# A change to a kernel

A Trainium2 kernel in Tile for eight cores. Each change is traced through the code before it is run; then its result is given, and at the end why.

## The inputs

From the reference program:

~~~python
kernel_name = 'mk_adj_resnorm_d2_adj_r2_de5e19'
_drawn_inputs = setup_float32
def setup_float32(seed: int=0):
    np.random.seed(seed)
    _w = jnp.asarray
    def _rec_inputs():
        import jax
        import jax.numpy as jnp
        _gk = jax.random.key(0)
        x = -9.806e-05 + 1 * jax.random.normal(jax.random.fold_in(_gk, 1), (2048, 64), jnp.float32)
        _a = jax.random.bernoulli(jax.random.fold_in(_gk, 2), 0.000976562, (2048, 2048))
        _af = _a.astype(jnp.float32)
        adj = _af
        return (x, adj)
    x, adj = _rec_inputs()
    def _L0_gnn_setup():
        import jax, jax.numpy as jnp
        import numpy as np
        N, D_IN, D_OUT = (4096, 64, 64)
        MAX_NEIGH = 100
        DECAY = 0.5
        key = jax.random.key(0)
        k1, k2, k3, k4 = jax.random.split(key, 4)
        stdv = 1.0 / np.sqrt(D_OUT)
        inputs = {'input': jax.random.normal(k1, (N, D_IN), dtype=jnp.float32), 'adj': jax.random.randint(k2, (N, N), 0, 2).astype(jnp.float32), 'weight': jax.random.uniform(k3, (D_IN, D_OUT), minval=-stdv, maxval=stdv, dtype=jnp.float32), 'bias': jax.random.uniform(k4, (D_OUT,), minval=-stdv, maxval=stdv, dtype=jnp.float32)}
        return inputs
    _L0_gnn_all = _L0_gnn_setup()
    _L0_gnn_in = {k: v for k, v in _L0_gnn_all.items() if k in ('weight', 'bias')}
    del _L0_gnn_all
    def _L1_gnn_setup():
        import jax, jax.numpy as jnp
        import numpy as np
        N, D_IN, D_OUT = (8192, 64, 64)
        AVG_DEG = 32.0
        L2_EPS = 1e-12
        key = jax.random.key(0)
        kx, ka, kw, kb = jax.random.split(key, 4)
        X = jax.random.normal(kx, (N, D_IN), dtype=jnp.float32)
        adj = (jax.random.uniform(ka, (N, N)) < AVG_DEG / N).astype(jnp.float32)
        bound = 1.0 / np.sqrt(2 * D_IN)
        W = jax.random.uniform(kw, (2 * D_IN, D_OUT), dtype=jnp.float32, minval=-bound, maxval=bound)
        b = jax.random.uniform(kb, (D_OUT,), dtype=jnp.float32, minval=-bound, maxval=bound)
        return {'X': X, 'adj': adj, 'W': W, 'b': b}
    _L1_gnn_all = _L1_gnn_setup()
    _L1_gnn_in = {k: v for k, v in _L1_gnn_all.items() if k in ('W', 'b')}
    del _L1_gnn_all
    return {'x': x, 'adj': adj, 'L0_gnn_weight': _L0_gnn_in['weight'], 'L0_gnn_bias': _L0_gnn_in['bias'], 'L1_gnn_W': _L1_gnn_in['W'], 'L1_gnn_b': _L1_gnn_in['b']}
def setup_float32(seed=0):
    import zlib
    import numpy as np
    out = dict(_drawn_inputs(seed))
    spreads = {}
    factors = {'L1_gnn_b': 3.942}
    for name, (base, spread) in spreads.items():
        noise = np.random.default_rng([zlib.crc32(name.encode()), seed]).standard_normal(out[name].shape)
        drawn = base * np.exp(spread * noise) if base else spread * noise
        out[name] = jnp.asarray(drawn.astype(out[name].dtype))
    for name, factor in factors.items():
        out[name] = (out[name] * factor).astype(out[name].dtype)
    return out
def setup_inputs():
    return {k: jnp.asarray(v).astype(jnp.bfloat16) for k, v in setup_float32(0).items()}
~~~

## The kernel

This version passes the check below.

~~~python
from concourse import bass, mybir
BF = mybir.dt.bfloat16
F32 = mybir.dt.float32
I16 = mybir.dt.int16
ALU = mybir.AluOpType
ACT = mybir.ActivationFunctionType
def input_shard_spec():
    return {"adj": (("core_a", "core_b", "hbm"), None)}
def kernel(tc, ins, outs):
    nc = tc.nc
    x, adj, w0, b0 = ins["x"], ins["adj"], ins["L0_gnn_weight"], ins["L0_gnn_bias"]
    w1, b1 = ins["L1_gnn_W"], ins["L1_gnn_b"]
    out = outs[0]
    V, S, G, T = nc.vector, nc.scalar, nc.gpsimd, nc.tensor
    with tc.sbuf_pool(name="sb", bufs=1) as sb, tc.psum_pool(name="ps", bufs=1) as ps:
        a = sb.tile([128, 2, 2048], BF, name="a")
        adj_v = adj[:, :].rearrange("(t p) j -> p t j", p=128)
        for c in (3, 2, 1, 0):
            nc.sync.dma_start(out=a[:, :, c * 512:(c + 1) * 512], in_=adj_v[:, :, c * 512:(c + 1) * 512])
        xs = sb.tile([128, 16, 64], BF, name="xs")
        nc.scalar.dma_start(out=xs[:], in_=x[:, :].rearrange("(b p) d -> p b d", p=128))
        wc = sb.tile([64, 2, 64], BF, name="wc")
        nc.scalar.dma_start(out=wc[:, 0, :], in_=w1[64:128, :])
        nc.scalar.dma_start(out=wc[:, 1, :], in_=w1[0:64, :])
        w0s = sb.tile([64, 64], BF, name="w0s")
        nc.scalar.dma_start(out=w0s[:], in_=w0[:, :])
        b0c = sb.tile([64, 1], BF, name="b0c")
        nc.scalar.dma_start(out=b0c[:], in_=b0[:].unsqueeze(1))
        b1r = sb.tile([1, 64], BF, name="b1r")
        nc.scalar.dma_start(out=b1r[:], in_=b1[:].unsqueeze(0))
        xo = sb.tile([128, 2, 64], BF, name="xo")
        pid = nc.scalar.partition_id()
        nc.scalar.dma_start(out=xo[:], in_=x[bass.ds(pid * 256, 256), :].rearrange("(t p) d -> p t d", p=128))
        ident = sb.tile([128, 128], BF, name="ident")
        G.memset(ident[:], 0.0)
        G.affine_select(out=ident[:], in_=ident[:], compare_op=ALU.not_equal, fill=1.0, base=0,
                        pattern=[[-1, 128]], channel_multiplier=1)
        tri = sb.tile([128, 128], BF, name="tri")
        G.memset(tri[:], -128.0)
        G.affine_select(out=tri[:], in_=tri[:], compare_op=ALU.is_ge, fill=0.0, base=0,
                        pattern=[[-1, 128]], channel_multiplier=1)
        G.affine_select(out=tri[:], in_=tri[:], compare_op=ALU.not_equal, fill=12800.0, base=0,
                        pattern=[[-1, 128]], channel_multiplier=1)
        step = sb.tile([128, 160], BF, name="step")
        V.memset(step[:], 0.0)
        V.memset(step[:, 0:16], -128.0)
        sel = sb.tile([16, 16, 128], BF, name="sel")
        G.memset(sel[:], 0.0)
        G.affine_select(out=sel[:], in_=sel[:], compare_op=ALU.not_equal, fill=1.0, base=0,
                        pattern=[[-1, 16], [0, 128]], channel_multiplier=1)
        ones = sb.tile([128, 128], BF, name="ones")
        V.memset(ones[:], 1.0)
        eps64 = sb.tile([128, 1], F32, name="eps64")
        V.memset(eps64[:], 64e-5)
        eps1 = sb.tile([128, 1], F32, name="eps1")
        V.memset(eps1[:], 1e-5)
        rx = sb.tile([64, 192], BF, name="rx")
        G.memset(rx[:, 0:64], -1.0 / 64)
        G.affine_select(out=rx[:, 0:64], in_=rx[:, 0:64], compare_op=ALU.not_equal, fill=63.0 / 64, base=0,
                        pattern=[[-1, 64]], channel_multiplier=1)
        pw = ps.tile([64, 128], F32, name="pw", tag="misc")
        T.matmul(pw[:], lhsT=rx[:, 0:64], rhs=wc[:].rearrange("k a b -> k (a b)"), start=True, stop=True)
        V.tensor_copy(rx[:, 64:192], pw[:])
        pt = ps.tile([64, 64], BF, name="pt", tag="misc")
        T.transpose(pt[:], w0s[:], ident[0:64, 0:64])
        w0t = sb.tile([64, 64], BF, name="w0t")
        V.tensor_copy(w0t[:], pt[:])
        pg = ps.tile([64, 192], F32, name="pg", tag="misc")
        T.matmul(pg[:], lhsT=w0t[:], rhs=rx[:], start=True, stop=True)
        rg = sb.tile([64, 192], BF, name="rg")
        V.tensor_copy(rg[:], pg[:])
        pb = ps.tile([1, 192], F32, name="pb", tag="misc")
        T.matmul(pb[:], lhsT=b0c[:], rhs=rx[:], start=True, stop=True)
        rb = sb.tile([1, 192], BF, name="rb")
        V.tensor_copy(rb[:], pb[:])
        px = ps.tile([64, 2, 128], BF, name="px", tag="misc")
        for t in range(2):
            T.transpose(px[:, t, :], xo[:, t, :], ident[:])
        xt = sb.tile([64, 2, 128], BF, name="xt")
        V.tensor_copy(xt[:], px[:])
        at = sb.tile([128, 16, 256], BF, name="at")
        m = sb.tile([128, 16, 256], BF, name="m")
        w = sb.tile([128, 16, 256], I16, name="w")
        pS = ps.tile([128, 256], F32, name="pS")
        for c in (3, 2, 1, 0):
            pT = ps.tile([128, 4, 256], BF, name="pT", bufs=2)
            for k in range(4):
                b = 4 * c + k
                for t in range(2):
                    T.transpose(pT[:, k, t * 128:(t + 1) * 128], a[:, t, b * 128:(b + 1) * 128], ident[:])
            V.tensor_scalar(out=m[:, 4 * c:4 * c + 4, :], in0=pT[:], scalar1=0.0, scalar2=None, op0=ALU.not_equal)
            S.copy(out=at[:, 4 * c:4 * c + 4, :], in_=pT[:])
            for k in (3, 2, 1, 0):
                b = 4 * c + k
                T.matmul(pS[:], lhsT=step[:, 16 - b:16 - b + 128], rhs=m[:, b, :], start=(b == 15), stop=(k == 0), skip_group_check=True)
            s16 = sb.tile([16, 256], BF, name="s16", bufs=2)
            V.tensor_copy(s16[:], pS[0:16, :])
            for h in (1, 0):
                pv = ps.tile([128, 2, 256], F32, name="pv", bufs=2)
                for k in (1, 0):
                    b = 4 * c + 2 * h + k
                    T.matmul(pv[:, k, :], lhsT=tri[:], rhs=m[:, b, :], start=True, stop=False)
                    T.matmul(pv[:, k, :], lhsT=sel[:, b, :], rhs=s16[:], start=False, stop=True)
                b = 4 * c + 2 * h
                if h == 1:
                    S.activation(out=w[:, b:b + 2, :], in_=pv[:], func=ACT.Relu)
                else:
                    V.tensor_scalar(out=w[:, b:b + 2, :], in0=pv[:], scalar1=0.0, scalar2=None, op0=ALU.max)
        pG = ps.tile([64, 256], F32, name="pG")
        for b in range(15, -1, -1):
            T.matmul(pG[:], lhsT=xs[:, b, :], rhs=w[:, b, :].bitcast(BF), start=(b == 15), stop=(b == 0))
        gt = sb.tile([64, 2, 128], BF, name="gt")
        S.activation(out=gt[:].rearrange("k a b -> k (a b)"), in_=pG[:], func=ACT.Copy, scale=float(2 ** 27))
        U = ps.tile([128, 2, 192], F32, name="U", tag="misc")
        for t in range(2):
            T.matmul(U[:, t, :], lhsT=xt[:, t, :], rhs=rx[:], start=True, stop=False)
            T.matmul(U[:, t, :], lhsT=ones[0:1, :], rhs=rb[:], start=False, stop=False)
            T.matmul(U[:, t, :], lhsT=gt[:, t, :], rhs=rg[:], start=False, stop=True)
        junk = sb.tile([128, 2, 64], F32, name="junk")
        ss = sb.tile([128, 2], F32, name="ss")
        for t in range(2):
            S.activation(out=junk[:, t, :], in_=U[:, t, 0:64], func=ACT.Square, accum_out=ss[:, t:t + 1])
        r8 = sb.tile([128, 2], F32, name="r8")
        S.activation(out=r8[:], in_=ss[:], func=ACT.Sqrt, bias=eps64[:])
        V.reciprocal(r8[:], r8[:])
        mine = sb.tile([128, 2, 64], BF, name="mine")
        for t in range(2):
            V.tensor_scalar(out=mine[:, t, :], in0=U[:, t, 64:128], scalar1=r8[:, t:t + 1], scalar2=8.0,
                            op0=ALU.mult, op1=ALU.mult)
        every = sb.tile([128, 8, 128], BF, name="every")
        with tc.collective(replica_groups=[list(range(8))], shared_outs=[every[:]], sems=1) as cc:
            (recv,) = cc.sems
            cc.remote_dma_broadcast_einops(every[:], mine[:].rearrange("p a b -> p (a b)"), remote_sem=recv,
                                           repeat="R p f -> S p R f")
            cc.wait_inc(recv, 16, acquire=[every[:]])
        pD = ps.tile([128, 2], F32, name="pD", tag="pS")
        for t in range(2):
            for b in range(16):
                T.matmul(pD[:, t:t + 1], lhsT=at[:, b, t * 128:(t + 1) * 128], rhs=ones[:, 0:1],
                         start=(b == 0), stop=(b == 15))
        rdeg = sb.tile([128, 2], F32, name="rdeg")
        V.tensor_scalar(out=rdeg[:], in0=pD[:], scalar1=1.0, scalar2=1.0, op0=ALU.add, op1=ALU.max)
        V.reciprocal(rdeg[:], rdeg[:])
        pB = ps.tile([128, 64], F32, name="pB", tag="pG")
        T.matmul(pB[:], lhsT=ones[0:1, :], rhs=b1r[:], start=True, stop=True)
        x1 = sb.tile([128, 2, 64], F32, name="x1")
        Q = sb.tile([128, 2, 64], F32, name="Q")
        for t in range(2):
            V.tensor_scalar(out=x1[:, t, :], in0=U[:, t, 0:64], scalar1=r8[:, t:t + 1], scalar2=8.0,
                            op0=ALU.mult, op1=ALU.mult)
            V.tensor_scalar(out=Q[:, t, :], in0=U[:, t, 128:192], scalar1=r8[:, t:t + 1], scalar2=8.0,
                            op0=ALU.mult, op1=ALU.mult)
            V.tensor_tensor(out=Q[:, t, :], in0=Q[:, t, :], in1=pB[:], op=ALU.add)
            V.scalar_tensor_tensor(out=Q[:, t, :], in0=mine[:, t, :], scalar=rdeg[:, t:t + 1], in1=Q[:, t, :],
                                   op0=ALU.mult, op1=ALU.add)
        fin = sb.tile([128, 2, 64], BF, name="fin")
        for t in range(2):
            Z = ps.tile([128, 64], F32, name="Z", tag="pv", bufs=2)
            for b in range(16):
                T.matmul(Z[:], lhsT=at[:, b, t * 128:(t + 1) * 128],
                         rhs=every[:, b // 2, (b % 2) * 64:(b % 2) * 64 + 64], start=(b == 0), stop=(b == 15))
            z = sb.tile([128, 64], F32, name="z", bufs=2)
            V.scalar_tensor_tensor(out=z[:], in0=Z[:], scalar=rdeg[:, t:t + 1], in1=Q[:, t, :],
                                   op0=ALU.mult, op1=ALU.add)
            V.tensor_scalar(out=z[:], in0=z[:], scalar1=0.0, scalar2=None, op0=ALU.max)
            s2 = sb.tile([128, 1], F32, name="s2", bufs=2)
            j2 = sb.tile([128, 64], F32, name="j2", bufs=2)
            S.activation(out=j2[:], in_=z[:], func=ACT.Square, accum_out=s2[:])
            V.tensor_scalar(out=s2[:], in0=s2[:], scalar1=1e-24, scalar2=None, op0=ALU.max)
            S.activation(out=s2[:], in_=s2[:], func=ACT.Sqrt)
            V.reciprocal(s2[:], s2[:])
            u = sb.tile([128, 64], F32, name="u", bufs=2)
            V.scalar_tensor_tensor(out=u[:], in0=z[:], scalar=s2[:], in1=x1[:, t, :], op0=ALU.mult, op1=ALU.add)
            st = sb.tile([128, 6], F32, name="st", bufs=2)
            V.bn_stats(out=st[:], in_=u[:])
            mv = sb.tile([128, 2], F32, name="mv", bufs=2)
            V.bn_aggr(out=mv[:], in_=st[:])
            rs = sb.tile([128, 1], F32, name="rs", bufs=2)
            S.activation(out=rs[:], in_=mv[:, 1:2], func=ACT.Sqrt, bias=eps1[:])
            V.reciprocal(rs[:], rs[:])
            V.tensor_scalar(out=fin[:, t, :], in0=u[:], scalar1=mv[:, 0:1], scalar2=rs[:], op0=ALU.subtract,
                            op1=ALU.mult)
        full = sb.tile([128, 8, 128], BF, name="full")
        with tc.collective(replica_groups=[list(range(8))], shared_outs=[full[:]], sems=1) as cc:
            (recv,) = cc.sems
            cc.remote_dma_broadcast_einops(full[:], fin[:].rearrange("p a b -> p (a b)"), remote_sem=recv,
                                           repeat="R p f -> S p R f")
            cc.wait_inc(recv, 16, acquire=[full[:]])
        nc.sync.dma_start(out=out[:, :].rearrange("(r t p) d -> p r t d", r=8, p=128),
                          in_=full[:].rearrange("p r (t d) -> p r t d", t=2))
~~~

## The check

Each version is built for the chip and then run in the instruction-level simulator with its race detector on. The run must end, and the outputs must be finite and agree with the reference within bounds. A version can fail by a data race, a semaphore race, a deadlock, NaN or inf, wrong values, a read of memory that it has not written, or a refusal by the build. The simulator fills memory that was never written with NaN and refuses most reads of bytes that still belong to an earlier tile. Tile gives a tile its slot at its first write; tiles of one tag take their slots in the order in which the code first writes them, while other ready work may be reordered; a deadlock over slots is found when the kernel is built.

## Change 1, to the kernel above

~~~diff
--- before.py
+++ after.py
@@ -4,187 +4,251 @@
 I16 = mybir.dt.int16
 ALU = mybir.AluOpType
 ACT = mybir.ActivationFunctionType
+ENG = mybir.EngineType
 def input_shard_spec():
     return {"adj": (("core_a", "core_b", "hbm"), None)}
 def kernel(tc, ins, outs):
     nc = tc.nc
+    with tc.sbuf_pool(name="sb", bufs=1) as sb, tc.psum_pool(name="ps", bufs=1) as ps:
+        with tc.manual_schedule(engines={ENG.PE, ENG.Activation, ENG.DVE, ENG.SP}):
+            body(tc, nc, ins, outs, sb, ps)
+def body(tc, nc, ins, outs, sb, ps):
     x, adj, w0, b0 = ins["x"], ins["adj"], ins["L0_gnn_weight"], ins["L0_gnn_bias"]
     w1, b1 = ins["L1_gnn_W"], ins["L1_gnn_b"]
     out = outs[0]
     V, S, G, T = nc.vector, nc.scalar, nc.gpsimd, nc.tensor
-    with tc.sbuf_pool(name="sb", bufs=1) as sb, tc.psum_pool(name="ps", bufs=1) as ps:
-        a = sb.tile([128, 2, 2048], BF, name="a")
-        adj_v = adj[:, :].rearrange("(t p) j -> p t j", p=128)
-        for c in (3, 2, 1, 0):
-            nc.sync.dma_start(out=a[:, :, c * 512:(c + 1) * 512], in_=adj_v[:, :, c * 512:(c + 1) * 512])
-        xs = sb.tile([128, 16, 64], BF, name="xs")
-        nc.scalar.dma_start(out=xs[:], in_=x[:, :].rearrange("(b p) d -> p b d", p=128))
-        wc = sb.tile([64, 2, 64], BF, name="wc")
-        nc.scalar.dma_start(out=wc[:, 0, :], in_=w1[64:128, :])
-        nc.scalar.dma_start(out=wc[:, 1, :], in_=w1[0:64, :])
-        w0s = sb.tile([64, 64], BF, name="w0s")
-        nc.scalar.dma_start(out=w0s[:], in_=w0[:, :])
-        b0c = sb.tile([64, 1], BF, name="b0c")
-        nc.scalar.dma_start(out=b0c[:], in_=b0[:].unsqueeze(1))
-        b1r = sb.tile([1, 64], BF, name="b1r")
-        nc.scalar.dma_start(out=b1r[:], in_=b1[:].unsqueeze(0))
-        xo = sb.tile([128, 2, 64], BF, name="xo")
-        pid = nc.scalar.partition_id()
-        nc.scalar.dma_start(out=xo[:], in_=x[bass.ds(pid * 256, 256), :].rearrange("(t p) d -> p t d", p=128))
-        ident = sb.tile([128, 128], BF, name="ident")
-        G.memset(ident[:], 0.0)
-        G.affine_select(out=ident[:], in_=ident[:], compare_op=ALU.not_equal, fill=1.0, base=0,
-                        pattern=[[-1, 128]], channel_multiplier=1)
-        tri = sb.tile([128, 128], BF, name="tri")
-        G.memset(tri[:], -128.0)
-        G.affine_select(out=tri[:], in_=tri[:], compare_op=ALU.is_ge, fill=0.0, base=0,
-                        pattern=[[-1, 128]], channel_multiplier=1)
-        G.affine_select(out=tri[:], in_=tri[:], compare_op=ALU.not_equal, fill=12800.0, base=0,
-                        pattern=[[-1, 128]], channel_multiplier=1)
-        step = sb.tile([128, 160], BF, name="step")
-        V.memset(step[:], 0.0)
-        V.memset(step[:, 0:16], -128.0)
-        sel = sb.tile([16, 16, 128], BF, name="sel")
-        G.memset(sel[:], 0.0)
-        G.affine_select(out=sel[:], in_=sel[:], compare_op=ALU.not_equal, fill=1.0, base=0,
-                        pattern=[[-1, 16], [0, 128]], channel_multiplier=1)
-        ones = sb.tile([128, 128], BF, name="ones")
-        V.memset(ones[:], 1.0)
-        eps64 = sb.tile([128, 1], F32, name="eps64")
-        V.memset(eps64[:], 64e-5)
-        eps1 = sb.tile([128, 1], F32, name="eps1")
-        V.memset(eps1[:], 1e-5)
-        rx = sb.tile([64, 192], BF, name="rx")
-        G.memset(rx[:, 0:64], -1.0 / 64)
-        G.affine_select(out=rx[:, 0:64], in_=rx[:, 0:64], compare_op=ALU.not_equal, fill=63.0 / 64, base=0,
-                        pattern=[[-1, 64]], channel_multiplier=1)
-        pw = ps.tile([64, 128], F32, name="pw", tag="misc")
-        T.matmul(pw[:], lhsT=rx[:, 0:64], rhs=wc[:].rearrange("k a b -> k (a b)"), start=True, stop=True)
-        V.tensor_copy(rx[:, 64:192], pw[:])
-        pt = ps.tile([64, 64], BF, name="pt", tag="misc")
-        T.transpose(pt[:], w0s[:], ident[0:64, 0:64])
-        w0t = sb.tile([64, 64], BF, name="w0t")
-        V.tensor_copy(w0t[:], pt[:])
-        pg = ps.tile([64, 192], F32, name="pg", tag="misc")
-        T.matmul(pg[:], lhsT=w0t[:], rhs=rx[:], start=True, stop=True)
-        rg = sb.tile([64, 192], BF, name="rg")
-        V.tensor_copy(rg[:], pg[:])
-        pb = ps.tile([1, 192], F32, name="pb", tag="misc")
-        T.matmul(pb[:], lhsT=b0c[:], rhs=rx[:], start=True, stop=True)
-        rb = sb.tile([1, 192], BF, name="rb")
-        V.tensor_copy(rb[:], pb[:])
-        px = ps.tile([64, 2, 128], BF, name="px", tag="misc")
-        for t in range(2):
-            T.transpose(px[:, t, :], xo[:, t, :], ident[:])
-        xt = sb.tile([64, 2, 128], BF, name="xt")
-        V.tensor_copy(xt[:], px[:])
-        at = sb.tile([128, 16, 256], BF, name="at")
-        m = sb.tile([128, 16, 256], BF, name="m")
-        w = sb.tile([128, 16, 256], I16, name="w")
-        pS = ps.tile([128, 256], F32, name="pS")
-        for c in (3, 2, 1, 0):
-            pT = ps.tile([128, 4, 256], BF, name="pT", bufs=2)
-            for k in range(4):
-                b = 4 * c + k
-                for t in range(2):
-                    T.transpose(pT[:, k, t * 128:(t + 1) * 128], a[:, t, b * 128:(b + 1) * 128], ident[:])
-            V.tensor_scalar(out=m[:, 4 * c:4 * c + 4, :], in0=pT[:], scalar1=0.0, scalar2=None, op0=ALU.not_equal)
-            S.copy(out=at[:, 4 * c:4 * c + 4, :], in_=pT[:])
-            for k in (3, 2, 1, 0):
-                b = 4 * c + k
-                T.matmul(pS[:], lhsT=step[:, 16 - b:16 - b + 128], rhs=m[:, b, :], start=(b == 15), stop=(k == 0), skip_group_check=True)
-            s16 = sb.tile([16, 256], BF, name="s16", bufs=2)
-            V.tensor_copy(s16[:], pS[0:16, :])
-            for h in (1, 0):
-                pv = ps.tile([128, 2, 256], F32, name="pv", bufs=2)
-                for k in (1, 0):
-                    b = 4 * c + 2 * h + k
-                    T.matmul(pv[:, k, :], lhsT=tri[:], rhs=m[:, b, :], start=True, stop=False)
-                    T.matmul(pv[:, k, :], lhsT=sel[:, b, :], rhs=s16[:], start=False, stop=True)
-                b = 4 * c + 2 * h
-                if h == 1:
-                    S.activation(out=w[:, b:b + 2, :], in_=pv[:], func=ACT.Relu)
-                else:
-                    V.tensor_scalar(out=w[:, b:b + 2, :], in0=pv[:], scalar1=0.0, scalar2=None, op0=ALU.max)
-        pG = ps.tile([64, 256], F32, name="pG")
+    one = lambda p, n: nc.const_aps.tensor(1.0, [p, n], BF)
+    a = sb.tile([128, 2, 2048], BF, name="a")
+    adj_v = adj[:, :].rearrange("(t p) j -> p t j", p=128)
+    for c in (3, 2, 1, 0):
+        nc.sync.dma_start(out=a[:, :, c * 512:(c + 1) * 512], in_=adj_v[:, :, c * 512:(c + 1) * 512])
+    xs = sb.tile([128, 16, 64], BF, name="xs")
+    nc.sync.dma_start(out=xs[:], in_=x[:, :].rearrange("(b p) d -> p b d", p=128))
+    xo = sb.tile([128, 2, 64], BF, name="xo")
+    pid = nc.sync.partition_id()
+    nc.sync.dma_start(out=xo[:], in_=x[bass.ds(pid * 256, 256), :].rearrange("(t p) d -> p t d", p=128))
+    wc = sb.tile([64, 2, 64], BF, name="wc")
+    nc.scalar.dma_start(out=wc[:], in_=w1[:, :].rearrange("(s k) o -> k s o", s=2))
+    w0s = sb.tile([64, 64], BF, name="w0s")
+    nc.scalar.dma_start(out=w0s[:], in_=w0[:, :])
+    b0c = sb.tile([64, 1], BF, name="b0c")
+    nc.gpsimd.dma_start(out=b0c[:], in_=b0[:].unsqueeze(1))
+    b1r = sb.tile([1, 64], BF, name="b1r")
+    nc.gpsimd.dma_start(out=b1r[:], in_=b1[:].unsqueeze(0))
+    ident = sb.tile([128, 128], BF, name="ident")
+    V.memset(ident[:], 0.0)
+    tri = sb.tile([128, 128], BF, name="tri")
+    V.memset(tri[:], -128.0)
+    rx = sb.tile([64, 192], BF, name="rx")
+    V.memset(rx[:, 0:64], -1.0 / 64)
+    step = sb.tile([128, 32], BF, name="step")
+    V.memset(step[:, 0:16], 1.0)
+    V.memset(step[:, 16:32], 0.0)
+    eps1 = sb.tile([128, 1], F32, name="eps1")
+    V.memset(eps1[:], 1e-5)
+    def diag(ap, n, fill, op):
+        G.affine_select(out=ap, in_=ap, compare_op=op, fill=fill, base=0, pattern=[[-1, n]], channel_multiplier=1)
+    diag(ident[:], 128, 1.0, ALU.not_equal)
+    diag(tri[:], 128, 0.0, ALU.is_ge)
+    diag(tri[:], 128, 12800.0, ALU.not_equal)
+    diag(rx[:, 0:64], 64, 63.0 / 64, ALU.not_equal)
+    nid = sb.tile([128, 128], BF, name="nid")
+    V.tensor_scalar(out=nid[:], in0=ident[:], scalar1=-128.0, scalar2=None, op0=ALU.mult)
+    wm = sb.tile([128, 1], F32, name="wm")
+    pw0 = ps.tile([128, 512], F32, name="pw0", tag="misc")
+    S.activation(out=wm[:], in_=eps1[:], func=ACT.Sqrt)
+    def warm(n, cols=512):
+        for _ in range(n):
+            T.matmul(pw0[:, 0:cols], lhsT=one(128, 128), rhs=one(128, cols), start=True, stop=True)
+    warm(7)
+    at = sb.tile([128, 16, 256], BF, name="at")
+    m = sb.tile([128, 16, 256], BF, name="m")
+    w = sb.tile([128, 16, 256], I16, name="w")
+    pS = ps.tile([128, 2, 16], F32, name="pS")
+    pTs = {}
+    def load_t(c):
+        pT = ps.tile([128, 4, 256], BF, name="pT", bufs=2)
+        for k in range(4):
+            b = 4 * c + k
+            for t in range(2):
+                T.transpose(pT[:, k, t * 128:(t + 1) * 128], a[:, t, b * 128:(b + 1) * 128], ident[:])
+        V.tensor_scalar(out=m[:, 4 * c:4 * c + 4, :], in0=pT[:], scalar1=0.0, scalar2=None, op0=ALU.not_equal)
+        pTs[c] = pT
+    def copy_at(c):
+        S.copy(out=at[:, 4 * c:4 * c + 4, :], in_=pTs[c][:])
+    ssb = {}
+    def count(c):
+        for k in (3, 2, 1, 0):
+            b = 4 * c + k
+            for t in range(2):
+                T.matmul(pS[:, t, :], lhsT=m[:, b, t * 128:(t + 1) * 128], rhs=step[:, 16 - b:32 - b],
+                         start=(b == 15 and t == 0), stop=(k == 0), skip_group_check=True)
+        s = sb.tile([128, 2, 16], BF, name="s16", bufs=2)
+        V.tensor_copy(s[:], pS[:])
+        ssb[c] = s
+    pvs = {}
+    def tri_mm(c, h):
+        pv = ps.tile([128, 2, 256], F32, name="pv", bufs=3)
+        for k in range(2):
+            T.matmul(pv[:, k, :], lhsT=tri[:], rhs=m[:, 4 * c + 2 * h + k, :], start=(k == 0), stop=False,
+                     skip_group_check=True)
+        pvs[c, h] = pv
+    def sel_mm(c, h, eng):
+        pv = pvs[c, h]
+        b0_ = 4 * c + 2 * h
+        for k in range(2):
+            for t in range(2):
+                T.matmul(pv[:, k, t * 128:(t + 1) * 128],
+                         lhsT=ssb[c][:, t, b0_ + k:b0_ + k + 1].to_broadcast([128, 128]), rhs=nid[:],
+                         start=False, stop=True, skip_group_check=True)
+        if eng is S:
+            S.activation(out=w[:, b0_:b0_ + 2, :], in_=pv[:], func=ACT.Relu)
+        else:
+            V.tensor_scalar(out=w[:, b0_:b0_ + 2, :], in0=pv[:], scalar1=0.0, scalar2=None, op0=ALU.max)
+    load_t(3)
+    pw = ps.tile([64, 128], F32, name="pw", tag="misc")
+    T.matmul(pw[:], lhsT=rx[:, 0:64], rhs=wc[:].rearrange("k a b -> k (a b)"), start=True, stop=True)
+    S.copy(out=rx[:, 64:192], in_=pw[:])
+    pt = ps.tile([64, 64], BF, name="pt", tag="pG")
+    T.transpose(pt[:], w0s[:], ident[0:64, 0:64])
+    w0t = sb.tile([64, 64], BF, name="w0t")
+    S.copy(out=w0t[:], in_=pt[:])
+    load_t(2)
+    copy_at(3)
+    pg = ps.tile([64, 192], F32, name="pg", tag="misc")
+    T.matmul(pg[:], lhsT=w0t[:], rhs=rx[:], start=True, stop=True)
+    rg = sb.tile([128, 192], BF, name="rg")
+    S.copy(out=rg[0:64, :], in_=pg[:])
+    S.copy(out=rg[64:128, :], in_=pg[:])
+    pb = ps.tile([1, 192], F32, name="pb", tag="pG")
+    T.matmul(pb[:], lhsT=b0c[:], rhs=rx[:], start=True, stop=True)
+    rb = sb.tile([1, 192], BF, name="rb")
+    S.copy(out=rb[:], in_=pb[:])
+    count(3)
+    tri_mm(3, 1)
+    tri_mm(3, 0)
+    sel_mm(3, 1, S)
+    load_t(1)
+    sel_mm(3, 0, S)
+    copy_at(2)
+    count(2)
+    tri_mm(2, 1)
+    tri_mm(2, 0)
+    sel_mm(2, 1, S)
+    sel_mm(2, 0, V)
+    load_t(0)
+    count(1)
+    tri_mm(1, 1)
+    tri_mm(1, 0)
+    copy_at(1)
+    sel_mm(1, 1, V)
+    sel_mm(1, 0, S)
+    count(0)
+    tri_mm(0, 1)
+    tri_mm(0, 0)
+    sel_mm(0, 1, S)
+    sel_mm(0, 0, V)
+    px = ps.tile([64, 2, 128], BF, name="px", tag="pS")
+    for t in range(2):
+        T.transpose(px[:, t, :], xo[:, t, :], ident[:])
+    xt = sb.tile([64, 2, 128], BF, name="xt")
+    S.copy(out=xt[:], in_=px[:])
+    pG = ps.tile([128, 256], F32, name="pG")
+    for b in range(14, -2, -2):
+        for h in range(2):
+            T.matmul(pG[h * 64:(h + 1) * 64, :], lhsT=xs[:, b + h, :], rhs=w[:, b + h, :].bitcast(BF),
+                     start=(b == 14), stop=(b == 0), tile_position=(0, 64 * h))
+    gt = sb.tile([128, 2, 128], BF, name="gt")
+    V.tensor_scalar(out=gt[:].rearrange("k a b -> k (a b)"), in0=pG[:], scalar1=float(2 ** 27), scalar2=None,
+                    op0=ALU.mult)
+    U = ps.tile([128, 2, 192], F32, name="U", tag="misc")
+    for t in range(2):
+        T.matmul(U[:, t, :], lhsT=xt[:, t, :], rhs=rx[:], start=(t == 0), stop=False, skip_group_check=True)
+        T.matmul(U[:, t, :], lhsT=one(1, 128), rhs=rb[:], start=False, stop=False, skip_group_check=True)
+    for t in range(2):
+        T.matmul(U[:, t, :], lhsT=gt[:, t, :], rhs=rg[:], start=False, stop=True, skip_group_check=True)
+    junk = sb.tile([128, 2, 64], F32, name="junk")
+    ss = sb.tile([128, 2], F32, name="ss")
+    S.activation(out=junk[:, 0, :], in_=U[:, 0, 0:64], func=ACT.Square, accum_out=ss[:, 0:1])
+    S.activation(out=junk[:, 1, :], in_=U[:, 1, 0:64], func=ACT.Square, accum_out=ss[:, 1:2])
+    r = sb.tile([128, 2], F32, name="r")
+    S.activation(out=r[:], in_=ss[:], func=ACT.Sqrt, scale=1.0 / 64, bias=eps1[:])
+    V.reciprocal(r[:], r[:])
+    mine = sb.tile([128, 2, 64], BF, name="mine")
+    S.activation(out=mine[:, 0, :], in_=U[:, 0, 128:192], func=ACT.Copy, scale=r[:, 0:1])
+    V.tensor_scalar(out=mine[:, 1, :], in0=U[:, 1, 128:192], scalar1=r[:, 1:2], scalar2=None, op0=ALU.mult)
+    every = sb.tile([128, 8, 128], BF, name="every")
+    with tc.collective(replica_groups=[list(range(8))], shared_outs=[every[:]], sems=1) as cc:
+        (recv,) = cc.sems
+        cc.remote_dma_broadcast_einops(every[:], mine[:].rearrange("p a b -> p (a b)"), remote_sem=recv,
+                                       repeat="R p f -> S p R f")
+        cc.wait_inc(recv, 16, acquire=[every[:]])
+    copy_at(0)
+    pB = ps.tile([128, 64], F32, name="pB", tag="pG")
+    T.matmul(pB[:], lhsT=one(1, 128), rhs=b1r[:], start=True, stop=True)
+    pD = ps.tile([128, 2], F32, name="pD", tag="pS")
+    for t in range(2):
         for b in range(15, -1, -1):
-            T.matmul(pG[:], lhsT=xs[:, b, :], rhs=w[:, b, :].bitcast(BF), start=(b == 15), stop=(b == 0))
-        gt = sb.tile([64, 2, 128], BF, name="gt")
-        S.activation(out=gt[:].rearrange("k a b -> k (a b)"), in_=pG[:], func=ACT.Copy, scale=float(2 ** 27))
-        U = ps.tile([128, 2, 192], F32, name="U", tag="misc")
-        for t in range(2):
-            T.matmul(U[:, t, :], lhsT=xt[:, t, :], rhs=rx[:], start=True, stop=False)
-            T.matmul(U[:, t, :], lhsT=ones[0:1, :], rhs=rb[:], start=False, stop=False)
-            T.matmul(U[:, t, :], lhsT=gt[:, t, :], rhs=rg[:], start=False, stop=True)
-        junk = sb.tile([128, 2, 64], F32, name="junk")
-        ss = sb.tile([128, 2], F32, name="ss")
-        for t in range(2):
-            S.activation(out=junk[:, t, :], in_=U[:, t, 0:64], func=ACT.Square, accum_out=ss[:, t:t + 1])
-        r8 = sb.tile([128, 2], F32, name="r8")
-        S.activation(out=r8[:], in_=ss[:], func=ACT.Sqrt, bias=eps64[:])
-        V.reciprocal(r8[:], r8[:])
-        mine = sb.tile([128, 2, 64], BF, name="mine")
-        for t in range(2):
-            V.tensor_scalar(out=mine[:, t, :], in0=U[:, t, 64:128], scalar1=r8[:, t:t + 1], scalar2=8.0,
-                            op0=ALU.mult, op1=ALU.mult)
-        every = sb.tile([128, 8, 128], BF, name="every")
-        with tc.collective(replica_groups=[list(range(8))], shared_outs=[every[:]], sems=1) as cc:
-            (recv,) = cc.sems
-            cc.remote_dma_broadcast_einops(every[:], mine[:].rearrange("p a b -> p (a b)"), remote_sem=recv,
-                                           repeat="R p f -> S p R f")
-            cc.wait_inc(recv, 16, acquire=[every[:]])
-        pD = ps.tile([128, 2], F32, name="pD", tag="pS")
-        for t in range(2):
-            for b in range(16):
-                T.matmul(pD[:, t:t + 1], lhsT=at[:, b, t * 128:(t + 1) * 128], rhs=ones[:, 0:1],
-                         start=(b == 0), stop=(b == 15))
-        rdeg = sb.tile([128, 2], F32, name="rdeg")
-        V.tensor_scalar(out=rdeg[:], in0=pD[:], scalar1=1.0, scalar2=1.0, op0=ALU.add, op1=ALU.max)
-        V.reciprocal(rdeg[:], rdeg[:])
-        pB = ps.tile([128, 64], F32, name="pB", tag="pG")
-        T.matmul(pB[:], lhsT=ones[0:1, :], rhs=b1r[:], start=True, stop=True)
-        x1 = sb.tile([128, 2, 64], F32, name="x1")
-        Q = sb.tile([128, 2, 64], F32, name="Q")
-        for t in range(2):
-            V.tensor_scalar(out=x1[:, t, :], in0=U[:, t, 0:64], scalar1=r8[:, t:t + 1], scalar2=8.0,
-                            op0=ALU.mult, op1=ALU.mult)
-            V.tensor_scalar(out=Q[:, t, :], in0=U[:, t, 128:192], scalar1=r8[:, t:t + 1], scalar2=8.0,
-                            op0=ALU.mult, op1=ALU.mult)
-            V.tensor_tensor(out=Q[:, t, :], in0=Q[:, t, :], in1=pB[:], op=ALU.add)
-            V.scalar_tensor_tensor(out=Q[:, t, :], in0=mine[:, t, :], scalar=rdeg[:, t:t + 1], in1=Q[:, t, :],
-                                   op0=ALU.mult, op1=ALU.add)
-        fin = sb.tile([128, 2, 64], BF, name="fin")
-        for t in range(2):
-            Z = ps.tile([128, 64], F32, name="Z", tag="pv", bufs=2)
-            for b in range(16):
-                T.matmul(Z[:], lhsT=at[:, b, t * 128:(t + 1) * 128],
-                         rhs=every[:, b // 2, (b % 2) * 64:(b % 2) * 64 + 64], start=(b == 0), stop=(b == 15))
-            z = sb.tile([128, 64], F32, name="z", bufs=2)
-            V.scalar_tensor_tensor(out=z[:], in0=Z[:], scalar=rdeg[:, t:t + 1], in1=Q[:, t, :],
-                                   op0=ALU.mult, op1=ALU.add)
-            V.tensor_scalar(out=z[:], in0=z[:], scalar1=0.0, scalar2=None, op0=ALU.max)
-            s2 = sb.tile([128, 1], F32, name="s2", bufs=2)
-            j2 = sb.tile([128, 64], F32, name="j2", bufs=2)
-            S.activation(out=j2[:], in_=z[:], func=ACT.Square, accum_out=s2[:])
-            V.tensor_scalar(out=s2[:], in0=s2[:], scalar1=1e-24, scalar2=None, op0=ALU.max)
-            S.activation(out=s2[:], in_=s2[:], func=ACT.Sqrt)
-            V.reciprocal(s2[:], s2[:])
-            u = sb.tile([128, 64], F32, name="u", bufs=2)
-            V.scalar_tensor_tensor(out=u[:], in0=z[:], scalar=s2[:], in1=x1[:, t, :], op0=ALU.mult, op1=ALU.add)
-            st = sb.tile([128, 6], F32, name="st", bufs=2)
-            V.bn_stats(out=st[:], in_=u[:])
-            mv = sb.tile([128, 2], F32, name="mv", bufs=2)
-            V.bn_aggr(out=mv[:], in_=st[:])
-            rs = sb.tile([128, 1], F32, name="rs", bufs=2)
-            S.activation(out=rs[:], in_=mv[:, 1:2], func=ACT.Sqrt, bias=eps1[:])
-            V.reciprocal(rs[:], rs[:])
-            V.tensor_scalar(out=fin[:, t, :], in0=u[:], scalar1=mv[:, 0:1], scalar2=rs[:], op0=ALU.subtract,
-                            op1=ALU.mult)
-        full = sb.tile([128, 8, 128], BF, name="full")
-        with tc.collective(replica_groups=[list(range(8))], shared_outs=[full[:]], sems=1) as cc:
-            (recv,) = cc.sems
-            cc.remote_dma_broadcast_einops(full[:], fin[:].rearrange("p a b -> p (a b)"), remote_sem=recv,
-                                           repeat="R p f -> S p R f")
-            cc.wait_inc(recv, 16, acquire=[full[:]])
-        nc.sync.dma_start(out=out[:, :].rearrange("(r t p) d -> p r t d", r=8, p=128),
-                          in_=full[:].rearrange("p r (t d) -> p r t d", t=2))
+            T.matmul(pD[:, t:t + 1], lhsT=at[:, b, t * 128:(t + 1) * 128], rhs=one(128, 1),
+                     start=(t == 0 and b == 15), stop=(b == 0), skip_group_check=True)
+    x1 = sb.tile([128, 2, 64], F32, name="x1")
+    Q = sb.tile([128, 2, 64], F32, name="Q")
+    b1b = sb.tile([128, 64], F32, name="b1b")
+    V.tensor_copy(b1b[:], pB[:])
+    for t in range(2):
+        V.tensor_scalar(out=x1[:, t, :], in0=U[:, t, 0:64], scalar1=r[:, t:t + 1], scalar2=None, op0=ALU.mult)
+        V.scalar_tensor_tensor(out=Q[:, t, :], in0=U[:, t, 64:128], scalar=r[:, t:t + 1], in1=b1b[:],
+                               op0=ALU.mult, op1=ALU.add)
+    deg = sb.tile([128, 2], F32, name="deg")
+    V.tensor_scalar(out=deg[:], in0=pD[:], scalar1=1.0, scalar2=1.0, op0=ALU.add, op1=ALU.max)
+    fl = sb.tile([128, 2], F32, name="fl")
+    V.scalar_tensor_tensor(out=fl[:], in0=deg[:], scalar=1e-24, in1=deg[:], op0=ALU.mult, op1=ALU.mult)
+    for t in range(2):
+        V.scalar_tensor_tensor(out=Q[:, t, :], in0=Q[:, t, :], scalar=deg[:, t:t + 1], in1=mine[:, t, :],
+                               op0=ALU.mult, op1=ALU.add)
+    Z = ps.tile([128, 2, 64], F32, name="Z", tag="misc")
+    for t in range(2):
+        for b in range(16):
+            T.matmul(Z[:, t, :], lhsT=at[:, b, t * 128:(t + 1) * 128],
+                     rhs=every[:, b // 2, (b % 2) * 64:(b % 2) * 64 + 64], start=(t == 0 and b == 0), stop=(b == 15),
+                     skip_group_check=True)
+    z = sb.tile([128, 2, 64], F32, name="z")
+    V.tensor_tensor(out=z[:], in0=Z[:], in1=Q[:], op=ALU.add)
+    o = sb.tile([128, 2, 64], F32, name="o")
+    S.activation(out=o[:], in_=z[:], func=ACT.Relu)
+    s2 = sb.tile([128, 2], F32, name="s2")
+    j2 = sb.tile([128, 2, 64], F32, name="j2")
+    for t in range(2):
+        V.scalar_tensor_tensor(out=j2[:, t, :], in0=z[:, t, :], scalar=0.0, in1=z[:, t, :], op0=ALU.max,
+                               op1=ALU.mult, accum_out=s2[:, t:t + 1])
+    V.tensor_tensor(out=s2[:], in0=s2[:], in1=fl[:], op=ALU.max)
+    n = sb.tile([128, 2], F32, name="n")
+    S.activation(out=n[:], in_=s2[:], func=ACT.Sqrt)
+    u = sb.tile([128, 2, 64], F32, name="u")
+    su = sb.tile([128, 2], F32, name="su")
+    sq = sb.tile([128, 2], F32, name="sq")
+    for t in range(2):
+        V.scalar_tensor_tensor(out=u[:, t, :], in0=x1[:, t, :], scalar=n[:, t:t + 1], in1=o[:, t, :], op0=ALU.mult,
+                               op1=ALU.add, accum_out=su[:, t:t + 1])
+        S.activation(out=junk[:, t, :], in_=u[:, t, :], func=ACT.Square, accum_out=sq[:, t:t + 1])
+    mean = sb.tile([128, 2], F32, name="mean")
+    V.tensor_scalar(out=mean[:], in0=su[:], scalar1=1.0 / 64, scalar2=None, op0=ALU.mult)
+    q = sb.tile([128, 2], F32, name="q")
+    V.tensor_tensor(out=q[:], in0=mean[:], in1=mean[:], op=ALU.mult)
+    V.scalar_tensor_tensor(out=q[:], in0=s2[:], scalar=1e-5, in1=q[:], op0=ALU.mult, op1=ALU.subtract)
+    rs = sb.tile([128, 2], F32, name="rs")
+    for t in range(2):
+        S.activation(out=rs[:, t:t + 1], in_=sq[:, t:t + 1], func=ACT.Sqrt, scale=1.0 / 64, bias=q[:, t:t + 1])
+    V.reciprocal(rs[:], rs[:])
+    fin = sb.tile([128, 2, 64], BF, name="fin")
+    for t in range(2):
+        V.tensor_scalar(out=fin[:, t, :], in0=u[:, t, :], scalar1=mean[:, t:t + 1], scalar2=rs[:, t:t + 1],
+                        op0=ALU.subtract, op1=ALU.mult)
+    full = sb.tile([128, 8, 128], BF, name="full")
+    with tc.collective(replica_groups=[list(range(8))], shared_outs=[full[:]], sems=1) as cc:
+        (recv,) = cc.sems
+        cc.remote_dma_broadcast_einops(full[:], fin[:].rearrange("p a b -> p (a b)"), remote_sem=recv,
+                                       repeat="R p f -> S p R f")
+        cc.wait_inc(recv, 16, acquire=[full[:]])
+    nc.sync.dma_start(out=out[:, :].rearrange("(r t p) d -> p r t d", r=8, p=128),
+                      in_=full[:].rearrange("p r (t d) -> p r t d", t=2))
~~~

### Trace

**1. The hunks.**
- Scheduling: `tc.manual_schedule` for PE, Activation, DVE and SP, so code order is issue order there.
- Loads: `xs`, `xo` and the partition id go to SP, `b0c` and `b1r` to GpSimd, and `wc` is one DMA with swapped halves.
- Constants: `sel`, `ones` and `eps64` go; `nid`, `one(...)`, a 32-column `step` and a warm-up tile `pw0` arrive.
- Counting: `pS` becomes [128,2,16], with `m` stationary. `sel_mm` broadcasts a count column as the stationary operand.
- PSUM tags: `misc` 1, `pS` 1, `pT` 2, `pv` 3, `pG` 1.
- Reduction: `pG` takes two column tiles, and `rg` is doubled to 128 partitions.
- Tail: unnormalised `z`, with accumulated sums in place of `bn_stats`.

**2. PSUM space.** 1+1+2+3+1 = 8 banks. The largest tiles, `pw0` [128,512] F32, `pT` [128,4,256] BF and `pv` [128,2,256] F32, are 2048 B each. Exactly eight banks fit.

**3. Does `step` give the right counts?** The slice `step[:, 16 - b:32 - b]` holds 1 at column j when 16-b+j < 16, so when j < b. For b=15 it is 1:17, 15 ones and a zero; for b=7 it is 9:25, seven ones; for b=0 it is 16:32, all zeros. Both halves have memsets. Column j therefore collects blocks later than j. After `count(3)` columns 12..15 are final, and `sel_mm(3, ·)` reads only those. Counts are small integers (mean degree 2), exact in BF.

**4. Does the shared start flag lose one half of `pS`?** Only b=15, t=0 has start. It clears the bank's bits over all quadrants (M=128) and writes columns 0..15. Then t=1 finds clear bits on columns 16..31 and overwrites; later blocks add. The Trainium skill's PSUM page describes this as the valid idiom for groups with disjoint columns. No second start follows in that bank before `px`, so the running sum survives the mid-group copies.

**5. `pv`.** `start=(k == 0)` clears the bank; k=1 overwrites its own 256 columns. In `sel_mm`, lhsT[i',p] = s[i'] and rhs is -128·I, so out[p,i] = -128·s[i]: the old `sel` term. The four writes cover columns 0..511 and add to `tri`. At an edge the integer is 12800-128·rank, whose int16 pattern is 2^(-27-rank) as BF; elsewhere it is at most 0. Rectification makes that zero.

**6. Can fixed order deadlock over `pT`?** `load_t(1)` needs the slot of c=3, read by DVE's mask and by `copy_at(3)`. On Activation that copy follows the `rx` and `w0t` copies, whose PE sources precede `load_t(2)` or `load_t(1)`. `load_t(0)` needs `copy_at(2)`, which follows the relus of (3,1) and (3,0); both `sel_mm` precede `load_t(0)` on PE. No later `pT` tile needs the late `copy_at(0)`. No cycle arises.

**7. Over `pv`?** Slots in order, taking the tiles as released in that order too: (3,1)=0, (3,0)=1, (2,1)=2, (2,0)=0, (1,1)=1, (1,0)=2, (0,1)=0, (0,0)=1. `tri_mm(2,0)` waits for relu (3,1), already fed. `tri_mm(1,0)` waits for relu (2,1), behind only `copy_at(2)` on Activation. `tri_mm(0,0)` waits for DVE's relu (1,1), after `sel_mm(1,1)` on PE. Every release depends on earlier PE work.

**8. Single-slot tags and `s16`.** `misc`: `pw0`, `pw`, `pg`, `U`, `Z`. `Z` waits for DVE's `x1` and `Q`, which need `U` and `pB`; `pB` precedes `Z` on PE. `pG`: `pt`, `pb`, `pG`, `pB`, each read before the next in every relevant queue. `pS`: `px` waits for the copy in `count(0)`, then `pD` waits for `xt`. The `s16` tile of `count(1)` waits for `sel_mm(3,0)`, that of `count(0)` for `sel_mm(2,0)`, both earlier on PE. The orders close consistently.

**9. Column tiles in `pG`.** h=0 writes partitions 0..63 and h=1 64..127, at tile positions (0,0) and (0,64). Does the second start erase the first? The zero region is the bank times the written quadrants, 0-1 against 2-3, so the groups are independent. The Trainium skill's PSUM page also lets different column tiles access one bank on disjoint partitions. b runs 14, 12, ..., 0, so b+h covers 0..15 once.

**10. Projection.** `gt` holds the two partial sums on 128 partitions; `rg` repeats the weights on both halves, so K=128 adds them. `S.copy(out=rg[64:128, :], in_=pg[:])` moves to a quadrant-aligned partition start. `U` starts only at t=0; t=1 occupies columns 192..383 and overwrites on clear bits. 1536 B fits a bank.

**11. Swapped weights.** `wc[:,0]` is now W1 rows 0..63, so `U[...,64:128]` is the self term and `128:192` the neighbour term. `Q` reads the first and `mine` the second. r = 1/sqrt(ss/64 + 1e-5) equals the former 8/sqrt(ss + 64e-5).

**12. Tail algebra.** `Q` becomes deg·(self+bias)+mine, so `z` is deg times the old value. `s2` = sum relu(z)·z, floored by 1e-24·deg², the scaled old floor. u = n·x1+o is n times the old u. The last root takes sq/64 + 1e-5·n² - mean², which is n²(var+eps). The scale cancels in `fin`. An all-negative row gives n near 1e-12·deg and squares near 1e-24, representable in fp32. This needs `accum_out` to be a sum in both `scalar_tensor_tensor` forms; the printed lines do not define its reduction, so no fault is inferred.

**13. Operands and first reads.** `Z+Q` and `U` with `b1b` each have one PSUM tensor input. GpSimd only touches SBUF. `nid` follows `diag(ident...)`; DVE's memsets precede GpSimd's selections, so neither side waits on the other in a ring. `eps1` precedes `wm`. `pw0` is never read. `at` for c=0 is written by `copy_at(0)` before `pD` and `Z`. The new BF constant AP has its definition outside the printed lines.

**14. Bank conflicts and the exchange.** DVE and Activation both read `U` and `pT`; these are tracked tiles, whose same-bank accesses Tile orders. `every` is read after `acquire=[every[:]]`, and `copy_at(0)` touches neither it nor `mine`. `pid` is now taken on SP, the queue using it.

**15. Weighing.** No fault was followed to a failure. The riskiest new accesses are the shared start flags in `pS`, `pv` and `U`, closed by `start=(b == 15 and t == 0)` and its counterparts on disjoint columns. The slot orders in steps 6 to 8 contain no cycle. Residual risk lies in builder acceptance of the new operand forms and the accumulator's reduction. The forecast is that the check passes.

Verdict before the run: it passes the check (chance of passing: 83 in 100).

### Result

The version passed the check.

## Why change 1 passed

A near version was refused by the build:

~~~text
AssertionError: scalar_tensor_tensor: in0 and in1 cannot both be in PSUM; an instruction reads at most one non-scalar input from PSUM (copy one to SBUF first)
~~~

From that version to this one:

~~~diff
--- before.py
+++ after.py
@@ -171,6 +171,5 @@
     ss = sb.tile([128, 2], F32, name="ss")
     S.activation(out=junk[:, 0, :], in_=U[:, 0, 0:64], func=ACT.Square, accum_out=ss[:, 0:1])
-    V.scalar_tensor_tensor(out=junk[:, 1, :], in0=U[:, 1, 0:64], scalar=1.0, in1=U[:, 1, 0:64], op0=ALU.mult,
-                           op1=ALU.mult, accum_out=ss[:, 1:2])
+    S.activation(out=junk[:, 1, :], in_=U[:, 1, 0:64], func=ACT.Square, accum_out=ss[:, 1:2])
     r = sb.tile([128, 2], F32, name="r")
     S.activation(out=r[:], in_=ss[:], func=ACT.Sqrt, scale=1.0 / 64, bias=eps1[:])
~~~

The place where the near version of this rewrite broke is the pair of square sums that feed `r`. The passing line `S.activation(out=junk[:, 1, :], in_=U[:, 1, 0:64], func=ACT.Square, accum_out=ss[:, 1:2])` names `U` once. The near version had a DVE `scalar_tensor_tensor` with `in0=U[:, 1, 0:64]` and `in1=U[:, 1, 0:64]`, and the build refused it: at most one non-scalar input from PSUM. The rule comes from the message; the Trainium skill's PSUM page gives the same limit for VectorE and says that the chip reads the second such input as zeros without an error (not run here).

The other two-input DVE lines keep it. `b1b` is copied out of `pB` before it joins `U` in `Q`; `Z` meets `Q`, which is in SBUF; the `accum_out` line over `z` reads SBUF twice.

The shared PSUM banks of `pS`, `pv`, `U`, `pD` and `Z` hold because each has one start: `start=(b == 15 and t == 0)` in `pS`, `start=(k == 0)` in `pv`, `start=(t == 0)` in `U`, `start=(t == 0 and b == 15)` in `pD`, `start=(t == 0 and b == 0)` in `Z`. Other groups there use disjoint columns and overwrite on clear bits. In `pG` both column tiles start, in different quadrants. `every` is read only by the `Z` matmuls, which wait for the count through `acquire=[every[:]]`.

The trace in hindsight. The forecast was right. Step 13 applied the deciding rule, but only to "`Z+Q` and `U` with `b1b`"; it did not single out the square sums, where the near version fell. Steps 4, 5 and 9 closed the start flags correctly.

Step 7 is false in "`tri_mm(1,0)` waits for relu (2,1), behind only `copy_at(2)` on Activation": relu (3,1) and relu (3,0) also stand before it there. Both are fed by earlier PE work, so the absence of a cycle stands.

Step 12 left the reduction of `accum_out` open, and steps 13 and 15 the acceptance of the constant AP and new operand forms; the pass settles these for the build and the simulator.

To carry over. When elementwise work on a PSUM result is moved between ScalarE and VectorE, count the PSUM tensor inputs of each VectorE instruction: squaring a PSUM tile by naming it as both inputs is refused, while a ScalarE Square names it once.
